# Sparse path: attention denominators by one wide matmul, PSUM banks redistributed, and trailing tile work scheduled by a per-tile plan

A Trainium2 kernel in Tile, reviewed for correctness before it was run.

## The reference

~~~python
import numpy as np
import jax
import jax.numpy as jnp
def _softmax(x, axis=-1):
    return jax.nn.softmax(x, axis=axis)
def _gelu(x):
    return jax.nn.gelu(x, approximate=True)
def _silu(x):
    return jax.nn.silu(x)
def _sigmoid(x):
    return jax.nn.sigmoid(x)
def _layernorm(x, axis=-1, eps=1e-5):
    m = jnp.mean(x, axis=axis, keepdims=True)
    v = jnp.var(x, axis=axis, keepdims=True)
    return (x - m) / jnp.sqrt(v + eps)
def _scatter_add(tgt, idx, src, axis=0):
    return tgt.at[idx].add(src)
def _segment_sum(src, seg, n):
    return jax.ops.segment_sum(src, seg, n)
kernel_name = 'mk_adj_resnorm_d2_adj_1024_a8bcc8'
def setup_inputs(seed: int = 0):
    np.random.seed(seed)
    _w = jnp.asarray
    def _rec_inputs():
        import jax
        import jax.numpy as jnp
        _gk = jax.random.key(seed)
        x = -0.0002928 + 1 * jax.random.normal(jax.random.fold_in(_gk, 1), (3327, 1024), jnp.float32)
        _a = jax.random.bernoulli(jax.random.fold_in(_gk, 2), 0.00240457, (3327, 3327))
        _a = jnp.logical_or(_a, jnp.swapaxes(_a, -1, -2))
        _a = jnp.logical_or(_a, jnp.eye(3327, dtype=bool))
        adj = _a.astype(jnp.int32)
        return x, adj
    x, adj = _rec_inputs()
    def _L0_gnn_setup():
        import jax, jax.numpy as jnp
        import numpy as np
        NEG_SLOPE = 0.2
        key = jax.random.key(seed)
        k1, k2, k3, k4, k5 = jax.random.split(key, 5)
        C, IN, H, D = (4096, 1024, 8, 128)
        x = jax.random.normal(k1, (C, IN), dtype=jnp.float32)
        adj = jax.random.randint(k2, (C, C), 0, 2, dtype=jnp.int32)
        adj = jnp.maximum(adj, jnp.eye(C, dtype=jnp.int32))
        W = jax.random.normal(k3, (IN, H * D), dtype=jnp.float32) * (2.0 / (IN + H * D)) ** 0.5
        a_src = jax.random.normal(k4, (H, D), dtype=jnp.float32) * (2.0 / (H + D)) ** 0.5
        a_dst = jax.random.normal(k5, (H, D), dtype=jnp.float32) * (2.0 / (H + D)) ** 0.5
        return {'x': x, 'adj': adj, 'W': W, 'a_src': a_src, 'a_dst': a_dst}
    _L0_gnn_all = _L0_gnn_setup()
    _L0_gnn_in = {k: v for k, v in _L0_gnn_all.items() if k in ('W', 'a_src', 'a_dst', )}
    del _L0_gnn_all
    def _L1_gnn_setup():
        import jax, jax.numpy as jnp
        import numpy as np
        N = 8192
        F_IN = 1024
        F_OUT = 1024
        ALPHA = 0.2
        NEG_INF = -9000000000000000.0
        key = jax.random.key(seed)
        k0, k1, k2, k3, k4 = jax.random.split(key, 5)
        input = jax.random.normal(k0, (N, F_IN), dtype=jnp.float32)
        W = jax.random.normal(k1, (F_IN, F_OUT), dtype=jnp.float32) * np.sqrt(2.0 / (F_IN + F_OUT)).astype(np.float32)
        a1 = jax.random.normal(k2, (F_OUT, 1), dtype=jnp.float32) * 0.05
        a2 = jax.random.normal(k3, (F_OUT, 1), dtype=jnp.float32) * 0.05
        adj = jax.random.randint(k4, (N, N), 0, 2, dtype=jnp.int32)
        return {'input': input, 'adj': adj, 'W': W, 'a1': a1, 'a2': a2}
    _L1_gnn_all = _L1_gnn_setup()
    _L1_gnn_in = {k: v for k, v in _L1_gnn_all.items() if k in ('W', 'a1', 'a2', )}
    del _L1_gnn_all
    return {
        "x": x,
        "adj": adj,
        "L0_gnn_W": _L0_gnn_in["W"],
        "L0_gnn_a_src": _L0_gnn_in["a_src"],
        "L0_gnn_a_dst": _L0_gnn_in["a_dst"],
        "L1_gnn_W": _L1_gnn_in["W"],
        "L1_gnn_a1": _L1_gnn_in["a1"],
        "L1_gnn_a2": _L1_gnn_in["a2"],
    }
def reference(x, adj, L0_gnn_W, L0_gnn_a_src, L0_gnn_a_dst, L1_gnn_W, L1_gnn_a1, L1_gnn_a2):
    import jax
    import jax.numpy as jnp
    def _L0_gnn_ref(x, adj, W, a_src, a_dst):
        import jax, jax.numpy as jnp
        import numpy as np
        NEG_SLOPE = 0.2
        C = x.shape[0]
        H, D = a_src.shape
        h = (x @ W).reshape(C, H, D)
        h_heads = jnp.transpose(h, (1, 0, 2))
        alpha_src = jnp.einsum('hcd,hd->hc', h_heads, a_src)
        alpha_dst = jnp.einsum('hcd,hd->hc', h_heads, a_dst)
        e = alpha_src[:, :, None] + alpha_dst[:, None, :]
        e = jnp.where(e >= 0, e, NEG_SLOPE * e)
        e = jnp.where(adj[None] == 0, -jnp.inf, e)
        attn = jax.nn.softmax(e, axis=-1)
        out = jnp.einsum('hij,hjd->hid', attn, h_heads)
        return jnp.transpose(out, (1, 0, 2)).reshape(C, H * D)
    def _L1_gnn_ref(input, adj, W, a1, a2):
        import jax, jax.numpy as jnp
        import numpy as np
        N = 8192
        F_IN = 1024
        F_OUT = 1024
        ALPHA = 0.2
        NEG_INF = -9000000000000000.0
        h = input @ W
        f1 = h @ a1
        f2 = h @ a2
        e = jax.nn.leaky_relu(f1 + f2.T, negative_slope=ALPHA)
        neg = jnp.asarray(NEG_INF, dtype=e.dtype)
        scores = jnp.where(adj > 0, e, neg)
        attention = jax.nn.softmax(scores, axis=1)
        h_prime = attention @ h
        return jax.nn.relu(h_prime)
    x = _layernorm(x + _L0_gnn_ref(x, adj, L0_gnn_W, L0_gnn_a_src, L0_gnn_a_dst), axis=-1)
    x = _layernorm(x + _L1_gnn_ref(x, adj, L1_gnn_W, L1_gnn_a1, L1_gnn_a2), axis=-1)
    return x
~~~

## The kernel before

This version passed the check below.

Parts that the change does not touch are left out, as marked.

~~~python
from collections import deque
from contextlib import ExitStack
import concourse.bass as bass
import concourse.tile as tile
from concourse import mybir
from concourse._compat import with_exitstack
from concourse.masks import make_identity
F32 = mybir.dt.float32
BF16 = mybir.dt.bfloat16
U8 = mybir.dt.uint8
I32 = mybir.dt.int32
AF = mybir.ActivationFunctionType
OP = mybir.AluOpType
AX = mybir.AxisListType
PSUM = bass.MemoryType.PSUM
DRAM = bass.MemoryType.DRAM
P = 128
SLOPE = 0.2
EPS = 1e-5
NONE = 1 << 20
@with_exitstack
def kernel_body(
# ... lines 23 to 33 left out
):
    nc = tc.nc
    N, D = x.shape
    H, DH = a0_src.shape
    NT = (N + P - 1) // P
    NP = NT * P
    NPAIR = NT // 2
    NTH = NT // 2
    KT = D // P
    HALF = 512
    CT = 4
    CW = CT * P
    GR = 32
    KMAX = 32
    GT = 32
    NG = P // GT
    EB = 4
    NB = NG * EB + 1
    WD = NP // 8
    HW0 = D + 2 * H
    HW = D + 4
    HG = HW0
    CUTS = (0, 342, 684, D + 1)
    CUTS0 = (0, 347, 694, HW0)
    NX = KMAX + 2 + H
    NY = NX + 2
    XO, XL = 1 + H, 2 + H
# ... lines 61 to 70 left out
    const = ctx.enter_context(tc.tile_pool(name="const", bufs=1))
    scratch = ctx.enter_context(tc.tile_pool(name="scratch", bufs=1, space=DRAM))
    ident = const.tile([P, P], F32, name="ident")
    make_identity(nc, ident)
    x1_d = [scratch.tile([P, D], F32, name=f"x1_d{t}") for t in range(NT)]
    h0_d = scratch.tile([NP, HW0], F32, name="h0_d")
    y_d = scratch.tile([NP, HW], F32, name="y_d")
    re_d = [scratch.tile([P, NB, H], F32, name=f"re_d{t}") for t in range(NT)]
    pen_d = [scratch.tile([P, NT, P], U8, name=f"pen_d{t}") for t in range(NT)]
    sd0 = const.tile([P, NT, 2, H], F32, name="sd0")
    cnt = const.tile([P, NT, 3], F32, name="cnt")
    loop = const.tile([P, NT], F32, name="loop")
    idx = const.tile([P, NT, NB], I32, name="idx")
    tgt = const.tile([P, NT, NB], F32, name="tgt")
    wt1 = const.tile([P, KT, D], F32, name="wt1")
    class Rows:
        def __init__(self, pool, nh, sd=None):
            self.sd = sd or pool.tile([P, NT, 2, nh], F32, name=f"sd{nh}")
            self.s, self.d = self.sd[:, :, 0, :], self.sd[:, :, 1, :]
            self.a, self.b, self.nb = (pool.tile([P, NT, nh], F32, name=f"{n}{nh}") for n in ("a", "b", "nb"))
# ... lines 91 to 111 left out
    class Phase:
        def __init__(self, ctx, name, banks):
            self.pool = ctx.enter_context(tc.tile_pool(name=name, bufs=1))
            self.psum = ctx.enter_context(tc.tile_pool(name=f"{name}_psum", bufs=1, space=PSUM))
            self.banks = banks
        def bank(self, tag, shape, name, dt=F32):
            return self.psum.tile(shape, dt, tag=tag, name=name, bufs=self.banks[tag])
        def sbuf(self, tag, shape, bufs, name=None, dt=F32):
            return self.pool.tile(shape, dt, tag=tag, name=name or tag, bufs=bufs)
# ... lines 121 to 146 left out
        def layer_norm(self, ys):
            for _ in self.norm_steps(ys):
                pass
        def row(self, rv, tiles, head):
            nt = len(tiles)
            tr = self.bank("T", [P, 4, P], "tr")
# ... lines 153 to 164 left out
        def iota(self, shape, pattern, name, mult=0, base=0):
            raw = self.pool.tile(shape, I32, tag="iota", bufs=1, name="iota")
            nc.gpsimd.iota(raw, pattern=pattern, base=base, channel_multiplier=mult)
            dst = self.pool.tile(shape, F32, bufs=1, name=name)
            nc.vector.tensor_copy(dst, raw)
            return dst
        def edge_constants(self):
            self.io_w = self.iota([P, WD], [[1, WD]], "io_w")
            self.io_q = self.iota([P, EB * P], [[2 * P, EB], [2, P // 8], [P // 4, 8]], "io_q", base=1)
            part = self.pool.tile([P, 3, NB], I32, bufs=1, name="part")
# ... lines 175 to 187 left out
            nums = self.pool.tile([P, 1], I32, bufs=1, name="nums")
            nc.vector.tensor_scalar(nums, part[:, 0, NB - 1 :], GT - 1, None, op0=OP.bitwise_and)
            self.mvs = [self.pool.tile([P, 3, NY], BF16, bufs=1, name=f"mvs{n}") for n in range(4)]
# ... lines 191 to 197 left out
            self.io_k = self.pool.tile([P, NB], F32, bufs=1, name="io_k")
            nc.vector.tensor_copy(self.io_k, part[:, 0, :])
            self.io_l = self.iota([P, KMAX], [[1, KMAX]], "io_l")
            self.bit = self.pool.tile([P, 8, KMAX], I32, bufs=1, name="bit")
            self.base = self.pool.tile([P, 8, KMAX], F32, bufs=1, name="base")
# ... lines 203 to 352 left out
    with ExitStack() as own, tc.manual_schedule():
# ... lines 354 to 366 left out
        def flip(t):
            xT[t] = ph.sbuf("xT", [P, KT, P], 3)
            for _ in ph.transposed(xT[t], xts.pop(t), (0, 1)):
                pass
        def project(t, c, paced=True):
            acc = accs[t, c] = bank("A", [P, CUTS0[c + 1] - CUTS0[c]], "mm")
            for k in range(KT):
# ... lines 374 to 431 left out
        wt = pool.tile([P, KT, HW0], F32, bufs=1, name="wt")
        arow = [pool.tile([1, D], F32, bufs=1, name=f"arow{n}") for n in range(2)]
        for n, a in enumerate((a0_src, a0_dst)):
            nc.sync.dma_start(arow[n], bass.AP(tensor=a.tensor, offset=a.offset, ap=[[D, 1], [1, D]]))
        av = pool.tile([P, D], F32, bufs=1, name="av")
# ... lines 437 to 442 left out
        one = pool.tile([1, P], F32, bufs=1, name="one")
# ... lines 444 to 448 left out
        masks = [pool.tile([P, NP], U8, bufs=1, name=f"ad{n}") for n in range(5)]
# ... lines 450 to 453 left out
        junk = pool.tile([P, NP], U8, bufs=1, name="junk")
        junk_h = pool.tile([P, DH], BF16, bufs=1, name="junk_h")
# ... lines 456 to 498 left out
        tri = pool.tile([P, P], F32, bufs=1, name="tri")
# ... lines 500 to 505 left out
        tri_b = pool.tile([P, P], BF16, bufs=1, name="tri_b")
# ... lines 507 to 512 left out
        all_b = pool.tile([P, P], BF16, bufs=1, name="all_b")
# ... lines 514 to 518 left out
        keep(2, 1)
        project(0, 2, False)
        keep(0, 2)
        lists[0].ends(tri_b)
        count(1)
        for _ in range(2):
            next(steps)
        project(1, 2, False)
        keep(1, 2)
        lists[0].ends2(all_b)
# ... lines 529 to 541 left out
        for t in range(3, NT):
# ... lines 543 to 545 left out
            if t == 12:
                n, own = NT - 1, pool.tile([P, NT], I32, bufs=1, name="own")
                nc.vector.memset(own[:, n:], 0)
                step, m = adj.ap[0][0] + 1, rows(n)
                nc.sync.dma_start(
                    own[:, :n], bass.AP(tensor=adj.tensor, offset=adj.offset, ap=[[step, P], [P * step, n]])
                )
                nc.sync.dma_start(
                    own[:m, n:], bass.AP(tensor=adj.tensor, offset=adj.offset + n * P * step, ap=[[step, m], [1, 1]])
                )
            if t == 16:
                nc.gpsimd.tensor_copy(loop, own)
            for c in (0, 1):
                project(t, c)
# ... lines 560 to 567 left out
        big = ph.sbuf("big", [P, NT, 2], 1)
        nc.vector.tensor_scalar(big[:, :, 0], cnt[:, :, 0], float(P) / KMAX, None, op0=OP.mult)
        nc.vector.tensor_copy(big[:, :, 1], cnt[:, :, 2])
        top = ph.sbuf("most", [P, 1], 1)
        nc.vector.tensor_reduce(top, big.rearrange("p a b -> p (a b)"), AX.X, OP.max)
        tr = bank("T", [1, P], "trc")
        nc.tensor.transpose(tr, top, ident)
        most = ph.sbuf("most1", [1, 1], 1)
        nc.vector.tensor_reduce(most, tr, AX.X, OP.max)
        flag = const.tile([1, 1], I32, name="flag")
        nc.vector.tensor_scalar(flag, most, float(P), None, op0=OP.is_gt)
    dense = nc.values_load(flag, min_val=0, max_val=1, skip_runtime_bounds_check_because="the result of a comparison")
    class Layer1:
# ... lines 581 to 586 left out
        def begin(self):
            self.acc = [self.ph.bank(tag, [P, CUTS[1]], "acc1") for tag in "AAS"]
        def finish(self):
            ri = self.ph.sbuf("ri", [P, H], 2)
            nc.vector.reciprocal(ri[:, :1], self.acc[2][:, D - CUTS[2] : D - CUTS[2] + 1])
            y = self.ph.sbuf("ys", [P, D], 4, "y1")
            for g in range(3):
                m = min(CUTS[g + 1], D) - CUTS[g]
                nc.scalar.activation(y[:, CUTS[g] : CUTS[g] + m], self.acc[g][:, :m], AF.Relu, scale=ri[:, :1])
            nc.vector.tensor_tensor(y, y, self.res, OP.add)
            self.ph.layer_norm([y])
            for r in pieces(self.t):
                nc.sync.dma_start(out[at(self.t, r), :], y[r])
    def layer1(targets, steps):
        targets[0].prepare()
        for t, tg in enumerate(targets):
            tg.begin()
            for j in range(steps):
                tg.step(j)
                if t and j == min(3, steps // 2):
                    targets[t - 1].finish()
                if t + 1 < NT:
                    if j == steps // 2:
                        targets[t + 1].prepare()
        targets[-1].finish()
    def sparse(own):
        ph = Phase(own, "sparse", {"A": 3, "S": 3, "T": 1, "E": 1})
        pool, bank, sbuf = ph.pool, ph.bank, ph.sbuf
        NS = 5
        srcs = [pool.tile([P, NG, HG], F32, bufs=1, name=f"src{n}") for n in range(NS)]
        ends = [pool.tile([P, 1, HG], F32, bufs=1, name=f"end{n}") for n in range(2)]
        r1 = Rows(pool, 1)
        ys = [pool.tile([P, HW], F32, bufs=1, name=f"y{n}") for n in range(3)]
        for y in ys:
            nc.vector.memset(y[:, D:], 0.0)
            nc.vector.memset(y[:, D : D + 1], 1.0)
        way = bank("E", [P, HALF], "way")
        ident_b = pool.tile([P, P], BF16, name="ident_b")
        nc.vector.tensor_copy(ident_b, ident)
        none_b = pool.tile([P, 1], BF16, name="none_b")
        nc.vector.memset(none_b, 0.0)
        io_t = ph.iota([P, P], [[1, P]], "io_t", base=1)
        wc = pool.tile([P, 2, KT], F32, bufs=1, name="wc")
        was = [pool.tile([P, HW], F32, bufs=1, name=f"wa{n}") for n in range(2)]
        wa = [w[:, :D] for w in was]
        owns = [pool.tile([P, HW0], F32, bufs=1, name=f"own{n}") for n in range(2)]
        on_marks = [pool.tile([P, D], F32, bufs=1, name=f"e{n}") for n in range(3)]
        prod = pool.tile([P, D], F32, bufs=1, name="prod")
        HK = KT // 2
        w11, w12 = wt1[:, :HK, :HALF], wt1[:, :HK, HALF:]
        w21, w22 = wt1[:, HK:, :HALF], wt1[:, HK:, HALF:]
        def parts_of(*bufs):
            return [b[:, :D].rearrange("p (a b) -> p a b", a=2) for b in bufs]
        t2, t3, t4 = parts_of(*on_marks[:2]), parts_of(on_marks[2], prod), parts_of(*owns)
        s1, s2 = (pool.tile([P, HK, P], F32, bufs=1, name=f"s{n}") for n in (1, 2))
        u2, u3, u4 = (pool.tile([P, HALF], F32, bufs=1, name=f"u{n}") for n in (2, 3, 4))
        def combine_weights():
            for n in range(2):
                k = slice(2 * n, 2 * n + 2)
                nc.vector.tensor_tensor(t3[n], w22[:, k, :], w12[:, k, :], OP.subtract)
            nc.vector.tensor_tensor(w12, w12, w11, OP.subtract)
            for n in range(2):
                k = slice(2 * n, 2 * n + 2)
                nc.vector.tensor_tensor(t2[n], w22[:, k, :], w12[:, k, :], OP.subtract)
                nc.vector.tensor_tensor(t4[n], w21[:, k, :], t2[n], OP.subtract)
        def score_weights():
            for n, a in enumerate((a1_src, a1_dst)):
                av = sbuf("z", [P, D], 1, "av")
                spread(av, a)
                for k in range(KT):
                    nc.vector.scalar_tensor_tensor(
                        prod, wt1[:, k, :], 1.0, av, op0=OP.mult, op1=OP.mult, accum_out=wc[:, n, k : k + 1]
                    )
                    if k % 3 == 2:
                        yield
                for g in range(2):
                    tr = bank("T", [P, 4, P], "tr")
                    for k in range(4):
                        nc.tensor.transpose(
                            tr[:, k, :], wc[:, n, 4 * g + k : 4 * g + k + 1].to_broadcast([P, P]), ident
                        )
                    nc.scalar.activation(wa[n][:, g * HALF : (g + 1) * HALF], tr.rearrange("p a b -> p (a b)"), AF.Copy)
                yield
        def run(work, steps=1):
            while work and steps:
                try:
                    next(work[0])
                    steps -= 1
                except StopIteration:
                    work.popleft()
        ahead = deque([score_weights()])
        listed = {}
        last = nc.gpsimd.to_reg(NP - 1)
        def gather(table, w, t, b):
            s = srcs[(t * EB + b) % NS] if b < EB else ends[t % 2]
            for g in range(NG if b < EB else 1):
                nc.gpsimd.indirect_dma_start(
                    out=s[:, g, :w], out_offset=None, in_=table[:, :],
                    in_offset=bass.IndirectOffsetOnAxis(ap=idx[:, t, b * NG + g : b * NG + g + 1], axis=0),
                    bounds_check=last, oob_is_err=False,
                )
            return s
        def get_edges(t):
            listed[t] = sbuf("re", [P, NB, H], 3)
            nc.sync.dma_start(listed[t], re_d[t])
        def marks(t):
            m = NB - 1
            oh = sbuf("oh", [P, m * GT + P], 2)
            parts = oh[:, : m * GT].rearrange("p (b t) -> p b t", t=GT), oh[:, m * GT :]
            nc.vector.tensor_tensor(
                parts[0], io_t[:, :GT].unsqueeze(1).to_broadcast([P, m, GT]),
                tgt[:, t, :m].unsqueeze(2).to_broadcast([P, m, GT]), OP.is_equal,
            )
            nc.vector.tensor_scalar(parts[1], io_t, tgt[:, t, m:], None, op0=OP.is_equal)
            return parts
        class Layer0:
            def __init__(self, t):
                self.t, self.src, self.made = t, {}, {}
            def prepare(self):
                self.re = listed.pop(self.t)
                self.oh, self.oh2 = marks(self.t)
                self.y = ys[self.t % 3]
                load_rows(self.y[:, :D], x, self.t)
                self.h = owns[self.t % 2]
                nc.sync.dma_start(self.h, h0_d[self.t * P : (self.t + 1) * P, :])
            def own(self):
                t, h = self.t, self.h
                es = self.es = sbuf("es0", [P, H], 2)
                nc.scalar.activation(es, sd0[:, t, 0, :], AF.Exp, scale=1 - SLOPE)
                nc.vector.tensor_tensor(es, es, h[:, D : D + H], OP.mult)
                nc.vector.tensor_tensor(es, es, h[:, D + H :], OP.max)
                nc.vector.tensor_scalar(es, es, loop[:, t : t + 1], None, op0=OP.mult)
                for n in range(H):
                    hn = h[:, n * DH : (n + 1) * DH]
                    nc.scalar.activation(hn, hn, AF.Copy, scale=es[:, n : n + 1])
            def begin(self):
                self.acc = [bank(tag, [P, 4, DH], "acc") for tag in ("AA", "AS")[self.t % 2]]
            def fetch(self, b):
                self.src[b] = gather(h0_d, HW0, self.t, b)
            def weights(self, b):
                s = self.src[b]
                ng, wide = (NG, GT) if b < EB else (1, P)
                blk = slice(b * NG, b * NG + ng)
                oh = self.oh[:, blk, :] if b < EB else self.oh2.unsqueeze(1)
                wp = way[:, (b % 4) * NG * H : (b % 4 * NG + ng) * H].rearrange("p (g h) -> p g h", g=ng)
                nc.vector.tensor_tensor(wp, s[:, :, D : D + H], self.re[:, blk, :], OP.mult)
                nc.vector.tensor_tensor(wp, wp, s[:, :, D + H : D + 2 * H], OP.max)
                w = sbuf("w", [P, NG, H], 4)[:, :ng]
                nc.scalar.activation(w, wp, AF.Copy)
                e = on_marks[(self.t * (EB + 1) + b) % 3].rearrange("p (g h t) -> p g h t", g=ng, h=H)
                nc.vector.tensor_tensor(
                    e, oh.unsqueeze(2).to_broadcast([P, ng, H, wide]),
                    wp.unsqueeze(3).to_broadcast([P, ng, H, wide]), OP.mult,
                )
                self.made[b] = w, e
            def sums(self, b):
                w, e = self.made[b]
                rowsof = self.src.pop(b)[:, :, :D].rearrange("p g (h d) -> p g h d", h=H)
                first = b == 0
                if b == EB:
                    for h in range(H):
                        nc.tensor.matmul(
                            self.acc[h // 4][:, h % 4, :], e[:, 0, h, :], rowsof[:, 0, h, :],
                            start=False, stop=h % 4 == 3,
                        )
                    nc.tensor.matmul(self.den, self.oh2, w[:, 0, :], start=False, stop=True)
                    return
                if b in (1, 2):
                    nc.tensor.matmul(
                        self.acc[b - 1].rearrange("p h d -> p (h d)"), ident, self.h[:, (b - 1) * HALF : b * HALF],
                        start=False, stop=False,
                    )
                elif b == 3:
                    nc.tensor.matmul(self.acc[0][:, 0, :1], ident_b, none_b, start=False, stop=False)
                for h in range(H):
                    for g in range(NG):
                        nc.tensor.matmul(
                            self.acc[h // 4][g * GT : (g + 1) * GT, h % 4, :], e[:, g, h, :], rowsof[:, g, h, :],
                            start=first and h % 4 == 0, stop=False,
                        )
                if b == 1:
                    self.den = bank("S", [P, H], "den")
                for n in (0, 1) if b == 1 else (b,)[: b]:
                    for g in range(NG):
                        nc.tensor.matmul(
                            self.den[g * GT : (g + 1) * GT, :], self.oh[:, n * NG + g, :], self.made[n][0][:, g, :],
                            start=n == 0, stop=False,
                        )
            def close(self):
                pass
            def finish(self):
                ri = sbuf("ri", [P, H], 2)
                nc.vector.tensor_tensor(ri, self.den, self.es, OP.add)
                nc.vector.reciprocal(ri, ri)
                t, row = self.t, self.y
                y = row[:, :D]
                for h in range(H):
                    yh = y[:, h * DH : (h + 1) * DH]
                    nc.vector.scalar_tensor_tensor(
                        yh, self.acc[h // 4][:, h % 4, :], ri[:, h : h + 1], yh, op0=OP.mult, op1=OP.add
                    )
                yield
                yield from ph.norm_steps([y])
                for n in range(2):
                    nc.vector.scalar_tensor_tensor(
                        prod, y, 1.0, wa[n], op0=OP.mult, op1=OP.mult, accum_out=r1.sd[:, t, n, :]
                    )
                    if n == 0:
                        yield
                nc.scalar.activation(row[:, D + 1 : D + 2], r1.d[:, t, :], AF.Exp)
                nc.scalar.activation(row[:, D + 2 : D + 3], r1.d[:, t, :], AF.Exp, scale=SLOPE)
                nc.sync.dma_start(y_d[t * P : (t + 1) * P, :], row)
        class Target:
            def __init__(self, t):
                self.t, self.src, self.made = t, {}, {}
            def prepare(self):
                t = self.t
                tr = way[:, 3 * P :]
                nc.tensor.transpose(tr, r1.s[:, t, :].to_broadcast([P, P]), ident)
                self.r = way[:, (t % 2) * P : (t % 2 + 1) * P].rearrange("p (g t) -> p g t", g=NG)
                nc.scalar.activation(
                    self.r.rearrange("p g t -> p (g t)"), tr, AF.Exp, scale=1 - SLOPE
                )
                self.oh, self.oh2 = marks(t)
                self.res = y1s[t % len(y1s)]
                nc.sync.dma_start(self.res, y_d[t * P : (t + 1) * P, :])
            def own(self):
                t, res = self.t, self.res
                es = self.es = sbuf("es1", [P, 2], 2)
                nc.scalar.activation(es[:, 1:], r1.s[:, t, :], AF.Exp, scale=1 - SLOPE)
                nc.vector.scalar_tensor_tensor(
                    es[:, 1:], res[:, D + 1 : D + 2], es[:, 1:], res[:, D + 2 : D + 3], op0=OP.mult, op1=OP.max
                )
                nc.vector.tensor_tensor(es[:, :1], es[:, 1:], loop[:, t : t + 1], OP.mult)
            def fetch(self, b):
                self.src[b] = gather(y_d, HW, self.t, b)
            def begin(self):
                self.acc = {c: bank("A", [P, CUTS[1]], "acc1") for c in (2, 0, 1)}
            def weights(self, b):
                s = self.src[b]
                ng = NG if b < EB else 1
                wide = [P, ng, P // ng]
                raw = way[:, 2 * P : 3 * P].rearrange("p (g t) -> p g t", g=ng)
                r = self.r if b < EB else self.r.rearrange("p g t -> p (g t)").unsqueeze(1)
                oh = self.oh[:, b * NG : (b + 1) * NG, :] if b < EB else self.oh2.unsqueeze(1)
                nc.vector.tensor_tensor(raw, r, s[:, :, D + 1 : D + 2].to_broadcast(wide), OP.mult)
                nc.vector.tensor_tensor(raw, raw, s[:, :, D + 2 : D + 3].to_broadcast(wide), OP.max)
                es = sbuf("es", [P, P], 3).rearrange("p (g t) -> p g t", g=ng)
                nc.vector.tensor_tensor(es, raw, oh, OP.mult)
                self.made[b] = es
            def sums(self, b):
                es, s = self.made.pop(b), self.src.pop(b)
                for c in (2, 0, 1):
                    m = CUTS[c + 1] - CUTS[c]
                    for g in range(NG if b < EB else 1):
                        to = slice(g * GT, (g + 1) * GT) if b < EB else slice(0, P)
                        nc.tensor.matmul(
                            self.acc[c][to, :m], es[:, g, :], s[:, g, CUTS[c] : CUTS[c + 1]],
                            start=b == 0, stop=b == EB,
                        )
            def close(self):
                ri = sbuf("ri", [P, H], 2)
                nc.vector.tensor_tensor(ri[:, 2:3], self.acc[2][:, D - CUTS[2] : D - CUTS[2] + 1], self.es[:, :1], OP.add)
                nc.vector.reciprocal(ri[:, :1], ri[:, 2:3])
                nc.vector.tensor_tensor(ri[:, 1:2], ri[:, :1], self.es[:, :1], OP.mult)
                z = self.z = sbuf("z", [P, D], 1)
                for c in (2, 0, 1):
                    cut = slice(CUTS[c], min(CUTS[c + 1], D))
                    nc.scalar.activation(z[:, cut], self.res[:, cut], AF.Copy, scale=ri[:, 1:2])
                for c in (2, 0, 1):
                    cut = slice(CUTS[c], min(CUTS[c + 1], D))
                    nc.vector.scalar_tensor_tensor(
                        z[:, cut], self.acc[c][:, : cut.stop - cut.start], ri[:, :1], z[:, cut],
                        op0=OP.mult, op1=OP.add,
                    )
            def finish(self):
                self.xT = sbuf("xT", [P, KT, P], 2)
                turn = ph.transposed(self.xT, self.z, (0, 1))
                next(turn)
                yield
                next(turn)
                yield from self.second() if self.t % 2 else self.first()
            def product(self, a, w):
                self.p = bank("S", [P, HALF], "mm")
                for k in range(HK):
                    nc.tensor.matmul(self.p, a[:, k, :], w(k), start=k == 0, stop=k == HK - 1)
                    if k == 1:
                        yield
            def put(self, g, u, p, room):
                half = slice(g * HALF, (g + 1) * HALF)
                nc.vector.tensor_tensor(room, u, p, OP.add)
                nc.vector.scalar_tensor_tensor(
                    self.res[:, half], room, 0.0, self.res[:, half], op0=OP.max, op1=OP.add
                )
            def first(self):
                yield
                yield from self.product(self.xT, lambda k: w11[:, k, :])
                nc.scalar.activation(u2, self.p, AF.Copy)
                yield
                yield from self.product(self.xT[:, HK:, :], lambda k: w21[:, k, :])
                self.put(0, u2, self.p, u4)
                yield
            def second(self):
                before = tiles1[self.t - 1]
                a, b = before.xT, self.xT
                a1, a2, b1, b2 = a[:, :HK, :], a[:, HK:, :], b[:, :HK, :], b[:, HK:, :]
                nc.vector.tensor_tensor(s1, b1, b2, OP.add)
                nc.vector.tensor_tensor(s2, s1, a1, OP.subtract)
                nc.vector.tensor_tensor(b1, a1, b1, OP.subtract)
                nc.vector.tensor_tensor(a2, a2, s2, OP.subtract)
                yield
                yield from self.product(s2, lambda k: t2[k // 2][:, k % 2, :])
                nc.vector.tensor_tensor(u2, u2, self.p, OP.add)
                yield
                yield from self.product(s1, lambda k: w12[:, k, :])
                p5 = self.p
                nc.vector.tensor_tensor(u4, u2, p5, OP.add)
                yield
                yield from self.product(b1, lambda k: t3[k // 2][:, k % 2, :])
                nc.vector.tensor_tensor(u3, u2, self.p, OP.add)
                self.put(1, u3, p5, u2)
                yield
                yield from self.product(b2, lambda k: t4[k // 2][:, k % 2, :])
                self.put(0, u3, self.p, u3)
                ahead.append(self.settle())
                yield
                yield from self.product(a2, lambda k: w22[:, k, :])
                before.put(1, u4, self.p, u4)
                ahead.append(before.settle())
                yield
            def settle(self):
                o = self.res[:, :D]
                yield from ph.norm_steps([o])
                for r in pieces(self.t):
                    nc.sync.dma_start(out[at(self.t, r), :], o[r])
        def pipeline(tiles, counts, get, lag=0):
            work = deque([iter(range(lag))])
            get(0)
            tiles[0].prepare()
            for b in range(EB + 1):
                tiles[0].fetch(b)
            tiles[0].weights(0)
            for t, tg in enumerate(tiles):
                late, *behind = counts[t % 2]
                tg.begin()
                for b in range(EB + 1):
                    if b == 0 and t:
                        tiles[t - 1].close()
                        run(work, late)
                    if b == 0 and t + 1 < NT:
                        get(t + 1)
                    if b == 2 and t + 1 < NT:
                        tiles[t + 1].prepare()
                    if b == 0:
                        tg.own()
                    if b < EB:
                        tg.weights(b + 1)
                    elif t + 1 < NT:
                        tiles[t + 1].weights(0)
                    tg.sums(b)
                    if t + 1 < NT:
                        tiles[t + 1].fetch(b)
                    if t:
                        run(work, behind[b])
                    if t or b:
                        run(ahead)
                work.append(tg.finish())
            tiles[-1].close()
            run(work, counts[0][0])
            run(ahead, -1)
            run(work, -1)
            run(ahead, -1)
        with tc.manual_schedule():
            pipeline([Layer0(t) for t in range(NT)], ((0, 1, 1, 1, 1, 1),) * 2, get_edges)
            combine_weights()
            tiles1 = [Target(t) for t in range(NT)]
            y1s = ys + was
            pipeline(tiles1, ((2, 1, 1, 2, 2, 2), (2, 2, 1, 2, 1, 0)), lambda t: None, lag=4)
    def by_pairs(own):
        ph = Phase(own, "dense", {"A": 4, "S": 2, "T": 2})
        pool, bank, sbuf = ph.pool, ph.bank, ph.sbuf
        r0, ph.r1 = Rows(pool, H, sd0), Rows(pool, 1)
        ones = pool.tile([P, GR], F32, name="ones")
        nc.vector.memset(ones, 1.0)
        part = pool.tile([P, 1], F32, name="part")
        nc.vector.memset(part, 1.0 / GR)
        ident_b = pool.tile([P, P], BF16, bufs=1, name="ident_b")
        nc.vector.tensor_copy(ident_b, ident)
        for t in range(NT):
            r0.weights(t)
            ad = sbuf("pen0", [P, NP], 1, "ad", BF16)
            load_adj(ad, t)
            nc.vector.tensor_scalar(ad, ad, 0.0, None, op0=OP.not_equal)
            pen = sbuf("pen1", [P, CT, NTH, P], 1, "pen", U8)[:, :2].rearrange("p a b c -> p (a b) c")
            for j0 in range(0, NT, 8):
                m = min(8, NT - j0)
                mt = bank("S", [P, 8, P], "mt", BF16)
                for j in range(m):
                    nc.tensor.transpose(mt[:, j, :], ad[:, (j0 + j) * P : (j0 + j + 1) * P], ident_b)
                nc.vector.tensor_copy(pen[:, j0 : j0 + m, :], mt[:, :m, :])
            nc.sync.dma_start(pen_d[t], pen)
        hs = [pool.tile([P, D + 1], F32, bufs=1, name=f"h{t}") for t in range(NT)]
        for t, h in enumerate(hs):
            nc.sync.dma_start(h[:, :D], h0_d[t * P : (t + 1) * P, :D])
        def project1(t):
# ... lines 992 to 994 left out
            for _ in ph.transposed(xT, xt):
                pass
            acc = [bank("A", [P, HALF], "mm") for _ in range(2)]
            for k in range(KT):
                for g in range(2):
                    nc.tensor.matmul(
                        acc[g], xT[:, k, :], wt1[:, k, g * HALF : (g + 1) * HALF], start=k == 0, stop=k == KT - 1
                    )
            h = hs[t]
            nc.gpsimd.memset(h[:, D:], 1.0)
            for g in range(2):
                nc.scalar.activation(h[:, g * HALF : (g + 1) * HALF], acc[g], AF.Copy)
            ph.a1 = []
            for n, a in enumerate((a1_src, a1_dst)):
                ph.a1.append(sbuf("ys", [P, D], 4, "a1"))
                spread(ph.a1[n], a)
            ph.score1(h[:, :D], t)
# ... lines 1012 to 1018 left out
        for c, (t0, nt) in enumerate(chunks):
# ... lines 1020 to 1024 left out
            for hd in range(H):
                r = ph.row(r0, range(t0, t0 + nt), hd)
                acc, total = bank("A", [P, CW], "acc"), bank("S", [P, CW], "sum")
                for j in range(NT):
                    e = sbuf("e", [P, CT, P], 4)[:, :nt, :]
                    nc.scalar.activation(e, r, AF.Relu, bias=r0.nb[:, j, hd : hd + 1], scale=r0.a[:, j, hd : hd + 1])
                    nc.vector.scalar_tensor_tensor(
                        e, e, r0.b[:, j, hd : hd + 1], pens[j // NTH][:, :nt, j % NTH, :], op0=OP.add, op1=OP.mult
                    )
                    nc.tensor.matmul(
                        acc[:, :w], hs[j][:, hd * DH : (hd + 1) * DH], e, start=j == 0, stop=j == NT - 1
                    )
                    nc.tensor.matmul(total[:GR, :w], ones, e, start=j == 0, stop=j == NT - 1)
                ot, so = sbuf("ot", [P, CW], 2), sbuf("so", [GR, CW], 1)
                nc.scalar.activation(so[:, :w], total[:GR, :w], AF.Copy)
                nc.scalar.activation(ot[:, :w], acc[:, :w], AF.Copy)
                rs = bank("T", [P, CT], "rs")
                for i in range(nt):
                    nc.tensor.matmul(rs[:, i : i + 1], so[:, i * P : (i + 1) * P], part[:GR], start=True, stop=True)
                ri = sbuf("ri", [P, H], 2)
                nc.vector.reciprocal(ri[:, :nt], rs[:, :nt])
                tr = bank("T", [P, 4, P], "tr")
                for i in range(nt):
                    nc.tensor.transpose(tr[:, i, :], ot[:, i * P : (i + 1) * P], ident)
                for i, y in enumerate(ys):
                    yh = y[:, hd * DH : (hd + 1) * DH]
                    nc.vector.scalar_tensor_tensor(yh, tr[:, i, :], ri[:, i : i + 1], yh, op0=OP.mult, op1=OP.add)
            ph.layer_norm(ys)
            for i, y in enumerate(ys):
# ... lines 1054 to 1078 left out
_INS = ["x", "adj", "L0_gnn_W", "L0_gnn_a_src", "L0_gnn_a_dst", "L1_gnn_W", "L1_gnn_a1", "L1_gnn_a2"]
_OUT = ((3327, 1024), "float32")
def kernel(**inputs):
# ... lines 1082 to 1086 left out
    for name in _INS:
        a = _np.ascontiguousarray(inputs[name])
        arrays[f"in_{name}_dram"] = a
        args.append(nc.dram_tensor(f"in_{name}_dram", a.shape, mybir.dt.from_np(a.dtype), kind="ExternalInput").ap())
    shape, dtype = _OUT
    o = nc.dram_tensor("out_dram", shape, mybir.dt.from_np(_np.dtype(dtype)), kind="ExternalOutput").ap()
# ... lines 1093 to 1097 left out
~~~

## The change

The layer-0 denominators are formed with one 32-by-128 matmul per block instead of four narrow ones. A block mask (`meets`) and a small matmul with `heads` then bring the sums back to one row per target. The accumulators take four "A" banks, which leaves two "S" banks. The trailing work of each tile is no longer drained from one queue: a plan names which tile's generator advances at each point, so that an even layer-1 tile's steps can overlap an odd tile's longer Winograd steps and fill TensorE more evenly.

~~~diff
--- before.py
+++ after.py
@@ -609,9 +609,9 @@
                     if j == steps // 2:
                         targets[t + 1].prepare()
         targets[-1].finish()
     def sparse(own):
-        ph = Phase(own, "sparse", {"A": 3, "S": 3, "T": 1, "E": 1})
+        ph = Phase(own, "sparse", {"A": 4, "S": 2, "T": 1, "E": 1})
         pool, bank, sbuf = ph.pool, ph.bank, ph.sbuf
         NS = 5
         srcs = [pool.tile([P, NG, HG], F32, bufs=1, name=f"src{n}") for n in range(NS)]
         ends = [pool.tile([P, 1, HG], F32, bufs=1, name=f"end{n}") for n in range(2)]
@@ -625,8 +625,21 @@
         nc.vector.tensor_copy(ident_b, ident)
         none_b = pool.tile([P, 1], BF16, name="none_b")
         nc.vector.memset(none_b, 0.0)
         io_t = ph.iota([P, P], [[1, P]], "io_t", base=1)
+        meets = pool.tile([NG * H, P], F32, name="meets")
+        nc.vector.tensor_reduce(
+            meets.rearrange("p (g t) -> p g t", g=NG)[:, :, 0], ident[: NG * H, : NG * H].rearrange("p (g h) -> p g h", g=NG),
+            AX.X, OP.max,
+        )
+        nc.vector.tensor_copy(
+            meets.rearrange("p (g t) -> p g t", g=NG)[:, :, 1:],
+            meets.rearrange("p (g t) -> p g t", g=NG)[:, :, :1].to_broadcast([NG * H, NG, GT - 1]),
+        )
+        heads = pool.tile([NG * H, H], F32, name="heads")
+        nc.vector.tensor_reduce(
+            heads, ident[: NG * H, : NG * H].rearrange("p (g h) -> p h g", g=NG), AX.X, OP.max
+        )
         wc = pool.tile([P, 2, KT], F32, bufs=1, name="wc")
         was = [pool.tile([P, HW], F32, bufs=1, name=f"wa{n}") for n in range(2)]
         wa = [w[:, :D] for w in was]
         owns = [pool.tile([P, HW0], F32, bufs=1, name=f"own{n}") for n in range(2)]
@@ -719,9 +732,9 @@
                 for n in range(H):
                     hn = h[:, n * DH : (n + 1) * DH]
                     nc.scalar.activation(hn, hn, AF.Copy, scale=es[:, n : n + 1])
             def begin(self):
-                self.acc = [bank(tag, [P, 4, DH], "acc") for tag in ("AA", "AS")[self.t % 2]]
+                self.acc = [bank("A", [P, 4, DH], "acc") for _ in range(2)]
             def fetch(self, b):
                 self.src[b] = gather(h0_d, HW0, self.t, b)
             def weights(self, b):
                 s = self.src[b]
@@ -730,10 +743,10 @@
                 oh = self.oh[:, blk, :] if b < EB else self.oh2.unsqueeze(1)
                 wp = way[:, (b % 4) * NG * H : (b % 4 * NG + ng) * H].rearrange("p (g h) -> p g h", g=ng)
                 nc.vector.tensor_tensor(wp, s[:, :, D : D + H], self.re[:, blk, :], OP.mult)
                 nc.vector.tensor_tensor(wp, wp, s[:, :, D + H : D + 2 * H], OP.max)
-                w = sbuf("w", [P, NG, H], 4)[:, :ng]
-                nc.scalar.activation(w, wp, AF.Copy)
+                w = sbuf("w", [P, NG, H], 4)
+                nc.scalar.activation(w, wp if b < EB else wp.to_broadcast([P, NG, H]), AF.Copy)
                 e = on_marks[(self.t * (EB + 1) + b) % 3].rearrange("p (g h t) -> p g h t", g=ng, h=H)
                 nc.vector.tensor_tensor(
                     e, oh.unsqueeze(2).to_broadcast([P, ng, H, wide]),
                     wp.unsqueeze(3).to_broadcast([P, ng, H, wide]), OP.mult,
@@ -748,9 +761,11 @@
                         nc.tensor.matmul(
                             self.acc[h // 4][:, h % 4, :], e[:, 0, h, :], rowsof[:, 0, h, :],
                             start=False, stop=h % 4 == 3,
                         )
-                    nc.tensor.matmul(self.den, self.oh2, w[:, 0, :], start=False, stop=True)
+                    nc.tensor.matmul(
+                        self.den[: NG * H, :P], w.rearrange("p g h -> p (g h)"), self.oh2, start=False, stop=True
+                    )
                     return
                 if b in (1, 2):
                     nc.tensor.matmul(
                         self.acc[b - 1].rearrange("p h d -> p (h d)"), ident, self.h[:, (b - 1) * HALF : b * HALF],
@@ -764,20 +779,24 @@
                             self.acc[h // 4][g * GT : (g + 1) * GT, h % 4, :], e[:, g, h, :], rowsof[:, g, h, :],
                             start=first and h % 4 == 0, stop=False,
                         )
                 if b == 1:
-                    self.den = bank("S", [P, H], "den")
+                    self.den = bank("S", [P, P + H], "den")
                 for n in (0, 1) if b == 1 else (b,)[: b]:
-                    for g in range(NG):
-                        nc.tensor.matmul(
-                            self.den[g * GT : (g + 1) * GT, :], self.oh[:, n * NG + g, :], self.made[n][0][:, g, :],
-                            start=n == 0, stop=False,
-                        )
+                    nc.tensor.matmul(
+                        self.den[: NG * H, :P], self.made[n][0].rearrange("p g h -> p (g h)"),
+                        self.oh[:, n * NG : (n + 1) * NG, :].rearrange("p g t -> p (g t)"),
+                        start=n == 0, stop=False,
+                    )
             def close(self):
                 pass
             def finish(self):
+                met = sbuf("met", [NG * H, P], 2)
+                nc.vector.tensor_tensor(met, self.den[: NG * H, :P], meets, OP.mult)
+                nc.tensor.matmul(self.den[:, P:], met, heads, start=True, stop=True)
+                yield
                 ri = sbuf("ri", [P, H], 2)
-                nc.vector.tensor_tensor(ri, self.den, self.es, OP.add)
+                nc.vector.tensor_tensor(ri, self.den[:, P:], self.es, OP.add)
                 nc.vector.reciprocal(ri, ri)
                 t, row = self.t, self.y
                 y = row[:, :D]
                 for h in range(H):
@@ -918,22 +937,26 @@
                 o = self.res[:, :D]
                 yield from ph.norm_steps([o])
                 for r in pieces(self.t):
                     nc.sync.dma_start(out[at(self.t, r), :], o[r])
-        def pipeline(tiles, counts, get, lag=0):
-            work = deque([iter(range(lag))])
+        def pipeline(tiles, plan, get):
+            left = []
+            def rest(t, n):
+                for who in plan[t % 2][n]:
+                    k = {"before": t - 1, "even": t - 2 + t % 2, "odd": t - 1 - t % 2}[who]
+                    if 0 <= k < len(left):
+                        next(left[k], None)
             get(0)
             tiles[0].prepare()
             for b in range(EB + 1):
                 tiles[0].fetch(b)
             tiles[0].weights(0)
             for t, tg in enumerate(tiles):
-                late, *behind = counts[t % 2]
                 tg.begin()
                 for b in range(EB + 1):
                     if b == 0 and t:
                         tiles[t - 1].close()
-                        run(work, late)
+                        rest(t, 0)
                     if b == 0 and t + 1 < NT:
                         get(t + 1)
                     if b == 2 and t + 1 < NT:
                         tiles[t + 1].prepare()
@@ -945,24 +968,29 @@
                         tiles[t + 1].weights(0)
                     tg.sums(b)
                     if t + 1 < NT:
                         tiles[t + 1].fetch(b)
-                    if t:
-                        run(work, behind[b])
+                    rest(t, b + 1)
                     if t or b:
                         run(ahead)
-                work.append(tg.finish())
+                left.append(tg.finish())
             tiles[-1].close()
-            run(work, counts[0][0])
-            run(ahead, -1)
-            run(work, -1)
+            for t in (NT, NT + 1):
+                for n in range(EB + 2):
+                    rest(t, n)
+                    run(ahead)
             run(ahead, -1)
         with tc.manual_schedule():
-            pipeline([Layer0(t) for t in range(NT)], ((0, 1, 1, 1, 1, 1),) * 2, get_edges)
+            one = ("before",)
+            pipeline([Layer0(t) for t in range(NT)], (((),) + (one,) * 5,) * 2, get_edges)
             combine_weights()
             tiles1 = [Target(t) for t in range(NT)]
             y1s = ys + was
-            pipeline(tiles1, ((2, 1, 1, 2, 2, 2), (2, 2, 1, 2, 1, 0)), lambda t: None, lag=4)
+            e, o = "even", "odd"
+            pipeline(
+                tiles1, (((e,), (o, e), (o, e), (o, o), (o, o), ()), ((o, o), (e, o), (e, o), (o,), (o, e), ())),
+                lambda t: None,
+            )
     def by_pairs(own):
         ph = Phase(own, "dense", {"A": 4, "S": 2, "T": 2})
         pool, bank, sbuf = ph.pool, ph.bank, ph.sbuf
         r0, ph.r1 = Rows(pool, H, sd0), Rows(pool, 1)
~~~

## The check

The check is the build for the chip, then a run in the instruction-level simulator with its race detector on. The run must end, and the outputs must be finite and agree with the reference within bounds. The ways it can end:

A. it passes
B. a data race: two accesses to the same memory (SBUF, PSUM or DRAM) that nothing orders, a PSUM bank conflict among them
C. a semaphore race: a wait that different increments can meet, or an increment or clear that is not ordered with a wait and can change what the wait sees
D. deadlock or hang: instructions wait on each other for ever, whether the build finds the cycle, the simulator stops, or the run times out
E. NaN or inf turns up in an output or on the way
F. wrong values: finite, but they differ from the reference by more than the check allows
G. a read of memory that was never written or still holds another tile's data, or an access out of bounds
H. the build refuses the kernel: no space, an operand or instruction that the hardware rules do not allow, or a check of the builder such as low-precision accumulation
I. the chip stops the program with an error

## The review, before the run

**Denominator algebra: sound.** `den[: NG * H, :P]` holds sum over p of w[p,g,h]·oh[p,g',t]. `meets` keeps g = g', and `heads` (1 where p % 8 == h) sums over g. For b == EB the weight is broadcast over g, so the mask picks it exactly once. All operands start at partition 0, with K = 32, M = 128 and N = 8.

**Written-bits: safe.** `den` is 136 fp32 in one bank. The late `start=True` into `den[:, P:]` clears bits across the bank, but the sum has closed and `met`, an input of that matmul, has already read it. All four groups of `w` are now written at b == EB.

**Banks: 4+2+1+1 = 8.** Layer 0 uses two A banks per tile over two tiles. `den(t)` is last read at loop t+1, n=2, before `den(t+2)` needs its slot. In layer 1, `p5` and the b1 product fit two S banks.

**SBUF.** `meets`, `heads` and two `met` add about 1.6 KiB. A rough sum of the visible tiles is near 205 KiB of about 208, so it is tight but probably fits.

**Call counts.** An even `finish` needs 6 calls and gets 3+3; an odd one needs 12 and gets 6+6. With NT = 26 the tail loop completes tiles 24 and 25. Layer 0 gets exactly 5 calls per tile, which suffices if `norm_steps` yields once. That body is not shown, and `next(left[k], None)` would hide a shortfall.

**Order between generators: the least trusted place.** The old queue finished odd tile O = 2m+1 before the next even tile F = 2m+2 began. The new odd plan is `((o, o), (e, o), (e, o), (o,), (o, e), ())`. In loop t = 2m+3 it gives:
- n=0: O calls 7 and 8.
- n=1: F call 1, O call 9.
- n=2: F call 2, O call 10.
- n=3: O call 11.
- n=4: O call 12, F call 3.

F call 1 executes `self.xT = sbuf("xT", [P, KT, P], 2)` and writes it. There are only two slots:
- O's own `xT` is still read by `product(b2, ...)` in calls 9 and 10.
- The xT of E = 2m is still read by `product(a2, ...)` in calls 11 and 12.

Three tiles are therefore live in two slots, first at t = 3. F's group-0 copy out of PSUM cannot get a slot before O call 10's matmuls at the earliest. F call 2's group-1 transposes precede those matmuls on TensorE. They need the single "T" bank, presumably the one `transposed` uses, and the stuck copy holds it.

The cycle is: copy waits for slot, slot waits for O's matmuls, those matmuls wait behind the transposes in order, and the transposes wait for the copy. Under `tc.manual_schedule()`, taken here as keeping the traced order, nothing can move ahead to break it. The build should report this.

**Second fault, if the schedule could get past that.** The even plan has `(o, e)` at n=2. O call 2 runs `nc.vector.tensor_tensor(a2, a2, s2, OP.subtract)` in place on E's xT. E call 6 then issues k = 2, 3 of `product(self.xT[:, HK:, :], ...)`. Those two chunks read a2 − s2 instead of a2, so the left half of every even tile's product is wrong. Dependency tracking would faithfully preserve that wrong order, so it is not a race. With s2 as large as the data, the error would be far above rounding.

**Other shared buffers.** `u2`, `u3`, `u4`, `s1` and `s2` are not touched by F until O has finished. `z` is rewritten only after its transposes. `y1s[t % 5]` is reloaded at loop 2m+4, b=2, after `settle` if `norm_steps` is short.

Chances: A 2%, B 1%, C 0%, D 62%, E 2%, F 27%, G 3%, H 3%, I 0%.

Forecast: D.

## The result

The version deadlocked.

~~~text
DeadlockException: Deadlock detected!
Tile xT_28510 (needed by I-28516, InstActivation from kernel.py::128) is waiting for a slot of tag 'xT' (without tag= or offset=, a tile's tag is its name) of pool 'sparse' (bufs=2); all of that tag's slots are held by xT_28223, xT_28354.
Tile tr_28540 (needed by I-28541, InstMatmult from kernel.py::125) is waiting for a slot of tag 'T' of pool 'sparse_psum' (bufs=1); all of that tag's slots are held by tr_28511.
If the tiles on a line above must be live at the same time, raise bufs= for their tag or give some of them another tag.
  line 1121, in kernel: with tile.TileContext(nc) as tc:
~~~

## The repair

A later version passed the same check. Against the failing version:

~~~diff
--- before.py
+++ after.py
@@ -906,36 +906,36 @@
                 self.put(0, u2, self.p, u4)
                 yield
             def second(self):
                 before = tiles1[self.t - 1]
                 a, b = before.xT, self.xT
                 a1, a2, b1, b2 = a[:, :HK, :], a[:, HK:, :], b[:, :HK, :], b[:, HK:, :]
                 nc.vector.tensor_tensor(s1, b1, b2, OP.add)
                 nc.vector.tensor_tensor(s2, s1, a1, OP.subtract)
                 nc.vector.tensor_tensor(b1, a1, b1, OP.subtract)
-                nc.vector.tensor_tensor(a2, a2, s2, OP.subtract)
                 yield
                 yield from self.product(s2, lambda k: t2[k // 2][:, k % 2, :])
                 nc.vector.tensor_tensor(u2, u2, self.p, OP.add)
+                nc.vector.tensor_tensor(s2, a2, s2, OP.subtract)
                 yield
                 yield from self.product(s1, lambda k: w12[:, k, :])
                 p5 = self.p
                 nc.vector.tensor_tensor(u4, u2, p5, OP.add)
                 yield
                 yield from self.product(b1, lambda k: t3[k // 2][:, k % 2, :])
                 nc.vector.tensor_tensor(u3, u2, self.p, OP.add)
                 self.put(1, u3, p5, u2)
                 yield
                 yield from self.product(b2, lambda k: t4[k // 2][:, k % 2, :])
                 self.put(0, u3, self.p, u3)
                 ahead.append(self.settle())
                 yield
-                yield from self.product(a2, lambda k: w22[:, k, :])
+                yield from self.product(s2, lambda k: w22[:, k, :])
                 before.put(1, u4, self.p, u4)
                 ahead.append(before.settle())
                 yield
             def settle(self):
                 o = self.res[:, :D]
                 yield from ph.norm_steps([o])
                 for r in pieces(self.t):
                     nc.sync.dma_start(out[at(self.t, r), :], o[r])
         def pipeline(tiles, plan, get):
~~~

## Which parts matter

Each of these was run through the same check:

- only the part of the repair at lines 915 to 915 (from `nc.vector.tensor_tensor(a2, a2, s2, OP.subtract)`) of the failing version: deadlocked, as before
- only the part of the repair at lines 919 to 919 (from `yield`) of the failing version: deadlocked, as before
- only the part of the repair at lines 932 to 932 (from `yield from self.product(a2, lambda k: w22[:, k, :])`) of the failing version: gave wrong values ("output 0 (3327, 1024): relative error 3.088e-01 (under 2e-2 is asked for); farthest at (3136, 805): 4.663717746734619 for -0.19008299708366394")
- the repair without its part at lines 915 to 915 (from `nc.vector.tensor_tensor(a2, a2, s2, OP.subtract)`) of the failing version: gave wrong values ("output 0 (3327, 1024): relative error 1.860e-01 (under 2e-2 is asked for); farthest at (3199, 548): 1.8924418687820435 for -0.5878168344497681")
- the repair without its part at lines 919 to 919 (from `yield`) of the failing version: gave wrong values ("output 0 (3327, 1024): relative error 2.968e-01 (under 2e-2 is asked for); farthest at (3136, 805): 4.78232479095459 for -0.19008299708366394")
- the repair without its part at lines 932 to 932 (from `yield from self.product(a2, lambda k: w22[:, k, :])`) of the failing version: deadlocked, as before

## Why

The fault is three live `xT` tiles in a tag with two slots, made by the new `plan` together with the late `product(a2, ...)` in `second()`.

**Code order.** Call E = 2m, O = 2m+1 and F = 2m+2. By the plan, E advances in loops 2m+1 and 2m+2, O in loops 2m+2 and 2m+3, and F from loop 2m+3 on. Loop 2m+3 uses `((o, o), (e, o), (e, o), (o,), (o, e), ())`, which traces as follows:

1. n=0: O calls 7 and 8.
2. n=1: F call 1 runs `self.xT = sbuf("xT", [P, KT, P], 2)` and the first half of `transposed`. O call 9 follows, with `product(b2, ...)`, k = 0 and 1.
3. n=2: F call 2 runs the second half of `transposed`. O call 10 follows, with k = 2 and 3 of `product(b2, ...)`.
4. n=3 and n=4: O calls 11 and 12 run `product(a2, ...)`.

Both holders, the `xT` of E and of O, were written in earlier calls. Their last readers come after F call 2: O's `xT` is read until call 10, and E's until call 12, through `a2`.

**The cycle.**
- The copy I-28516 fills xT_28510 and needs one of the slots held by xT_28223 and xT_28354.
- Either slot comes free only after matmuls of O call 10 or O call 12.
- On TensorE those stand behind the transpose I-28541 of F call 2.
- I-28541 needs a slot for tr_28540. The one slot of "T" is held by tr_28511, which I-28516 has yet to read.

The numbering fits: tr_28511, room for four transposes, then the activation I-28516. Among the lines shown, only `Target.finish` takes `xT` from the pool "sparse". The third request is tile 2's, in loop t = 3, so on this count the tiles belong to targets 0, 1 and 2. The message itself names no target.

The old `run(work, ...)` went on to the next generator only when `work[0]` was exhausted. O therefore ended before F asked for a slot, and two slots were enough.

**The repair.** Replacing `product(a2, ...)` by `product(s2, ...)` removes the deadlock. With that part alone the kernel builds and runs, and with everything else but not that part it deadlocks. E's `xT` then has its last reader in loop 2m+2, before F call 1. The slot really is free, so this is a cure and not a silenced check.

The other two parts restore the values. `s2` must become a2 − s2 after `product(s2, ...)` has used the old `s2`, or the final product gets the wrong operand (relative error 2.968e-01 without that line). The in-place `a2` line must go. If it stays, the new line yields a2 − 2·s2. The in-place line also runs in O call 2, ahead of E call 6, whose `product(self.xT[:, HK:, :], ...)` still has k = 2 and 3 to read. The run without that part gave 1.860e-01.

The denominator matmul, `meets`, `heads`, the bank split and the plan itself are untouched in the version that passed.

**Not settled.** No run has the early overwrite of E's `xT` as its only error. The run with the part at line 932 alone and the run without the part at line 919 differ only in whether the in-place line is there. In both, the only later reader of the overwritten half is E call 6, so the change from 2.968e-01 to 3.088e-01 is the overwrite's effect on top of the wrong final operand. Raising `bufs` of `xT` to 3, as the message suggests, would by this code leave that overwrite in place; not run. `transposed` and `tc.manual_schedule()` are not printed. That TensorE keeps the traced order is inferred from the outcome.

## On a chip

The build stops, so nothing reaches a chip. If the same order and slot count were written with explicit semaphores, the waits could not be met and the chip should hang too: the Trainium skill's "Debugging Trainium Hangs" names an unsatisfiable set of waits as a cause of kernel hangs, and its "TensorE: Matmul & The Clock Gate" says matmuls start in program order. The early overwrite of `a2` is plain ordered data flow in the code, so it would give wrong values on a chip as well (not run).

## The review in hindsight

The forecast and the mechanism were both right. The deciding step was to turn the plan tuples into numbered generator calls and set "F call 1 executes `self.xT = sbuf("xT", [P, KT, P], 2)`" against the remaining readers of the two older tiles. From there the review found the second edge, the single "T" bank held by the stuck copy. The tool's two lines are those two edges.

It left `transposed` and `manual_schedule` marked as presumed, which was fair because neither body is shown. The copy and transposes named in the message fit the presumption.

The second fault it named, O call 2 overwriting `a2` before E call 6, is also addressed by the repair, which stops writing into E's `xT`. No run has that fault alone. The two runs that differ only by the in-place line (3.088e-01 with it, 2.968e-01 without) show that it changes the output, but not how large its error would be by itself. No real flaw appears in the argument for D.

## What to carry to other kernels

When a queue that finished one tile's work before starting the next is replaced by an interleaved plan, number every generator call and list, for each rotating tag, the last reader of each older tile at the moment a new one is first written. If more tiles are live than `bufs`, check whether the releasing instruction sits behind the waiting one on an in-order engine. Check in-place updates across tiles as well: one that was safe after its neighbour had finished can now run ahead of the neighbour's remaining reads. Moving a last reader earlier, here by keeping the difference in `s2`, can free the slot without more memory.
